# A change to a kernel

A Trainium2 kernel in raw Bass. Each change is traced through the code before it is run; then its result is given, and at the end why.

## The inputs

From the reference program:

~~~python
kernel_name = 'mk_gnn_preln_d2_gnn_r8_2a121a'
~~~

The reference program's inputs, by name, type and shape:

~~~text
x: float32 [1250, 512]
src: int32 [40000]
dst: int32 [40000]
edge_attr_64: float32 [40000, 64]
edge_weight: float32 [40000]
L0_gnn_W1: float32 [1088, 512]
L0_gnn_b1: float32 [512]
L0_gnn_W2: float32 [512, 512]
L0_gnn_b2: float32 [512]
L0_gnn_W3: float32 [1024, 512]
L0_gnn_b3: float32 [512]
L0_gnn_W4: float32 [512, 512]
L0_gnn_b4: float32 [512]
L0_gnn_gamma: float32 [512]
L0_gnn_beta: float32 [512]
L1_gnn_U: float32 [512, 64]
L1_gnn_s: float32 [64]
L1_gnn_Vt: float32 [64, 512]
L1_gnn_bias: float32 [512]
~~~

## The kernel

This version passes the check below. Parts that the changes do not touch are left out, as marked.

~~~python
import concourse.bass as bass
from concourse import mybir
from concourse.alu_op_type import AluOpType as ALU
from contextlib import ExitStack
F32 = mybir.dt.float32
F32R = mybir.dt.float32r
I32 = mybir.dt.int32
ACT = mybir.ActivationFunctionType
AX = mybir.AxisListType
P = 128
H = 512
KC = H // P
N = 1250
NCH = -(-N // P)
NP = NCH * P
NTAIL = N - (NCH - 1) * P
E = 40000
SUB = 4
G = SUB * P
NG = -(-E // G)
FULL = E // G
ETAIL = E - FULL * G
ED = 64
R = 64
WIN = 32
LN_EPS = 1e-5
XMAX = 20.0
SQ = 2.0 ** 32
LNSQ = 32 * 0.6931471805599453
HALF = [(0, 64), (64, 128)]
ZERO_DMAS = 5
M_EARLY = 6
TA = 4
TB = 3
BATCH = [(0, 2), (2, 5), (5, NCH)]
NBLK = [(0, 512), (512, 512), (1024, 256)]
NPAIR = N // 2 + 1
Q = 4
QC = NP // Q
HALFN = NP // 2
EQ = 8
EC = NP // EQ
EWIN = 16
KEYS = EQ * EWIN
HSUB = SUB // 2
SBLK = [(0, HALFN // 2), (HALFN // 2, NPAIR - HALFN // 2)]
BLK = [range(0, 4), range(4, 8), range(8, NCH)]
# ... lines 48 to 54 stand in the diff
    def __add__(self, n):
        return At(self.reg, self.const + n)
    def val(self, mult=1, add=0):
        c = self.const * mult + add
        return c if self.reg is None else self.reg * (2 * SUB * mult) + c
    def group(self, mult=1, add=0):
        c = self.const // SUB * mult + add
        return c if self.reg is None else self.reg * (2 * mult) + c
    def pair(self, mult, add=0):
        c = self.const // (2 * SUB) * mult + add
        return c if self.reg is None else self.reg * mult + c
    @property
    def j(self):
        return self.const % SUB
    @property
    def par(self):
        return self.const // SUB % 2
    def has(self, n):
        return self.reg is not None or 0 <= self.const < n
def slots(eng, first, head, tail, last, step):
    for s in range(first, head):
        step(At(None, s))
    with eng.Fori(head // (2 * SUB), tail // (2 * SUB)) as i:
        for k in range(2 * SUB):
            step(At(i, k))
    for s in range(tail, last):
        step(At(None, s))
class Work:
    def __init__(self):
        self.of = {}
    def on(self, engine):
        def keep(program):
            self.of[engine] = program
        return keep
def stages(nc, wide_i, known, prologue, edge_narrow, edge_general, node, conv_general, final):
    def run(engine, e):
        prologue.of[engine](e)
        known(e)
        span = e.value_load(wide_i[0:1, 0:1], min_val=0, max_val=NP)
        with e.If(span < WIN):
            edge_narrow.of[engine](e)
        with e.Else():
            edge_general.of[engine](e)
        node.of[engine](e)
        with e.If(span > WIN - 1):
            conv_general.of[engine](e)
        final.of[engine](e)
    with nc.Block() as blk:
        @blk.vector
        def _(e):
            run("vector", e)
        @blk.gpsimd
        def _(e):
            run("gpsimd", e)
        @blk.scalar
        def _(e):
            run("scalar", e)
        @blk.sync
        def _(e):
            run("sync", e)
        @blk.tensor
        def _(e):
            run("tensor", e)
class Chain:
    def __init__(self, s, s_gather, s_go):
        self.s, self.s_gather, self.s_go = s, s_gather, s_go
        self.n = self.g = 0
    def run(self, engine, e, steps, t=0):
        total_n = sum(by for who, by, _ in steps if who != "gather")
        total_g = sum(by for who, by, _ in steps if who == "gather")
        n, g, after_gather = self.n, self.g, False
        for who, by, step in steps:
# ... lines 127 to 150 left out
def gnn_two_layers(nc, x, src_idx, dst_rows, src_cols, dst_cols, eaT, ew_cols, W1, b1, W2, b2, W3, b3, W4, b4,
# ... lines 152 to 179 left out
    with ctx:
        pst, sb, _ = scope()
# ... lines 182 to 237 left out
            e.wait_ge(q_w3, 16)
            e.tensor_copy(W3h[:], W3raw[:]).then_inc(s_w3x, 1)
            e.wait_ge(s_w3x, 1)
            e.tensor_tensor(W3l[:], W3raw[:], W3h[:], ALU.subtract).then_inc(s_w3x, 1)
        def xpart(e, b, f):
            n0, w = BLK[b][0] * P, len(BLK[b]) * P
            if b == 0 and f == 0:
                e.wait_ge(s_w3x, 2)
            if b:
                e.wait_ge(s_t, KC * (b - 1) + f + 1)
            for c in range(KC):
                for wt, a in ((W3h, nTh), (W3h, nTl), (W3l, nTh)):
                    e.matmul(pu[f][:, 0:w], wt[:, c, f * P:(f + 1) * P], a[:, c, n0:n0 + w],
                             start=c == 0 and wt is W3h and a is nTh, stop=False, skip_group_check=True)
        est, sb, _ = scope()
        base_b = sb("base_b", [P, NG, 4])
        base_i = sb("base_i", [1, 3 * NG], I32)
        W2h = sb("W2h", [P, KC, H], F32R)
        W2raw, W2l = twice(sb, "W2l", [P, KC, H])
        b2b = sb("b2b", [P, H])
        iota_q = sb("iota_q", [P, EC])
        iota_k = sb("iota_k", [P, KEYS])
        scol8 = sb("scol8", [P, NG * SUB])
        kcol = sb("kcol", [P, NG * SUB])
        wcol_hl = sb("wcol_hl", [P, NG * SUB, 2], F32R)
        xg = [sb("xg0", [P, SUB, H], F32R), xg1]
        zero = sb("zero", [P, H])
        ident_r = sb("ident_r", [P, P], F32R)
        idx = [sb(f"idx{i}", [P, SUB], I32) for i in range(2)]
        ea = [sb(f"ea{i}", [P, G]) for i in range(2)]
        db = [sb(f"db{i}", [64, G], I32) for i in range(2)]
        q_z = sem("q_z")
        q_in = [sem(f"e_in{i}") for i in range(2)]
        q_ix = [sem(f"e_ix{i}") for i in range(2)]
        q_ga = [sem(f"e_ga{i}") for i in range(2)]
        eaW2 = sb("eaW2", [P, H], F32R)
        eaW1 = [sb(f"eaW1_{i}", [P, H], F32R) for i in range(2)]
        def zero_agg(e, i):
            e.dma_start(agg_d[i * NP // ZERO_DMAS:(i + 1) * NP // ZERO_DMAS, :].rearrange("(p c) n -> p c n", p=P),
                        zero[:].rearrange("p (c n) -> p c n", c=1).to_broadcast([P, 2, H])).then_inc(q_z, 16)
        def zero_m(e, i, landed):
            e.dma_start(M_d[i * P * EQ:(i + 1) * P * EQ, :].rearrange("(p r b) n -> p r (b n)", p=P, b=2),
                        zero[:, 0:2 * EC].rearrange("p (r n) -> p r n", r=1).to_broadcast([P, EQ // 2, 2 * EC]))\
             .then_inc(landed, 16)
        def newton(e, link, var, r, t):
            link(e.tensor_tensor(t, r, r, ALU.mult))
            link(e.tensor_tensor(t, t, var, ALU.mult))
            link(e.tensor_scalar(t, t, -0.5, 1.5, ALU.mult, ALU.add))
            link(e.tensor_tensor(r, r, t, ALU.mult))
        st, sb1, ps1 = scope()
        with st:
            xs = sb1("xs", [P, NCH, H])
            hs = xs
            w1raw, w1l = twice(sb1, "w1l", [P, 2 * KC, H])
            wcraw = sb1("wcraw", [P, H])
            b1b = sb1("b1b", [P, H])
            dsti = sb1("dsti", [NG, G], I32)
            dcoli = sb1("dcoli", [P, NG * SUB], I32)
            scoli = sb1("scoli", [P, NG * SUB], I32)
            scolf = sb1("scolf", [P, NG * SUB])
            rem = sb1("rem", [P, NG * SUB])
            wcol = sb1("wcol", [P, NG * SUB])
            win = sb1("win", [NG, 4])
            mx = sb1("mx", [NG, 2])
            span = sb1("span", [NG, 3])
            far = sb1("far", [1, 5])
            iota_i = sb1("iota_i", [P, WIN], I32)
            iota_qi = sb1("iota_qi", [P, EC], I32)
            iop_i = sb1("iop_i", [P, 1], I32)
            stats = sb1("stats", [P, NCH, 6])
            mv = sb1("mv", [P, NCH, 2])
            var = sb1("var", [P, NCH])
# ... lines 310 to 316 stand in the diff
            pT = [ps1(f"pT{i}") for i in range(2)]
            pA = [ps1(f"pA{i}") for i in range(2)]
            pB = [ps1(f"pB{i}") for i in range(TB)]
            q_x = [sem(f"q_x{i}") for i in range(len(BATCH))]
            q_dst = sem("q_dst")
            q_col = sem("q_col")
            q_w1 = [sem(f"q_w1_{i}") for i in range(2)]
            q_w2 = sem("q_w2")
            q_b1 = sem("q_b1")
            q_b2 = sem("q_b2")
            q_win = sem("q_win")
            q_winb = sem("q_winb")
            q_sa = [sem(f"q_sa{i}") for i in range(TA)]
            q_sb = [sem(f"q_sb{i}") for i in range(TB)]
            c_g = Line(sem("c_g"))
            c_v = Line(sem("c_v"))
            c_a = sem("c_a")
            c_hT = sem("c_hT")
            c_tr = sem("c_tr")
            c_hi = sem("c_hi")
            c_lo = sem("c_lo")
            c_A = sem("c_A")
            c_B = sem("c_B")
            c_ta = sem("c_ta")
            c_tb = sem("c_tb")
            c_pad = sem("c_pad")
            v = {}
            prologue = Work()
            def a_stored(e):
                for i in range(TA):
                    e.wait_ge(q_sa[i], 16 * len(range(i, NCH, TA)))
            def b_stored(e, n=NCH):
                for i in range(TB):
                    e.wait_ge(q_sb[i], 32 * len(range(i, n, TB)))
            def store_b(e, c):
                i = c % TB
                if c == 0:
                    e.wait_ge(q_b1, 16)
                e.wait_ge(c_B, c + 1)
                if c >= TB:
                    e.wait_ge(q_sb[i], 32 * (c // TB))
                e.tensor_tensor(tb[i][:], pB[i][:, :], b1b[:], ALU.add).then_inc(c_tb, 1)
                e.wait_ge(c_tb, 3 * c + 1)
                e.tensor_copy(tbh[i][:], tb[i][:]).then_inc(c_tb, 1)
                e.wait_ge(c_tb, 3 * c + 2)
                e.tensor_tensor(tbl[i][:], tb[i][:], tbh[i][:], ALU.subtract).then_inc(c_tb, 1)
            def evac(e, c):
                i = c % 2
                e.wait_ge(c_tr, c + 1)
                e.activation(nTh[:, :, c * P:(c + 1) * P], pT[i][:, :].rearrange("p (k n) -> p k n", k=KC),
                             ACT.Copy).then_inc(c_hi, 1)
                if c >= 1:
                    store_a(e, c - 1)
            def store_a(e, c):
                i = c % TA
                e.wait_ge(c_A, c + 1)
                if c >= TA:
                    e.wait_ge(q_sa[i], 16 * (c // TA))
                e.activation(ta[i][:], pA[c % 2][:, :], ACT.Copy).then_inc(c_ta, 1)
            @prologue.on("vector")
            def _(e):
                def link(ins):
                    c_v.inc(ins)
                    e.wait_ge(c_v.sem, c_v.n)
                def later():
                    e.wait_ge(c_v.sem, c_v.n)
                def variances(i):
                    c0, c1 = BATCH[i]
                    e.wait_ge(q_x[i], (16, 16, 32)[i])
                    for c in range(c0, c1):
                        c_v.inc(e.bn_stats(stats[:, c, :], xs[:, c, :]))
# ... lines 388 to 441 left out
                def bases():
# ... lines 443 to 452 left out
                    link(e.tensor_scalar(far[0:1, 3:4], far[0:1, 3:4], float(BROWS * P - WIN), float(NP), ALU.is_gt, ALU.mult))
# ... lines 454 to 535 left out
            def _(e):
                e.wait_ge(c_g.sem, 4)
                def table(c, half, bank):
                    n = 0
                    for a, w, part in ((nTh, w1h, "w1h"), (nTl, w1h, None), (nTh, w1l, "w1l")):
                        if part and c == 0:
                            e.wait_ge(c_v.sem, v[part, half])
                        if half == 0 and a is nTl:
# ... lines 544 to 614 left out
                    rows = slice(c * P, (c + 1) * P)
                    e.wait_ge(c_tb, 3 * c + 3)
                    e.dma_start(Bh_d[rows, :], tbh[c % TB][:].bitcast(F32)).then_inc(q_sb[c % TB], 16)
                    e.dma_start(Bl_d[rows, :], tbl[c % TB][:].bitcast(F32)).then_inc(q_sb[c % TB], 16)
            def settled(e):
                e.wait_ge(c_B, NCH)
                e.wait_ge(c_ta, NCH)
                e.wait_ge(c_tb, 3 * NCH)
                a_stored(e)
                b_stored(e)
                e.wait_ge(q_z, 16 * (ZERO_DMAS + M_EARLY))
                e.wait_ge(q_b2, 16)
                for i in range(2):
                    e.wait_ge(q_in[i], 48)
                    e.wait_ge(q_ga[i], 64)
        e_narrow, e_general, node, c_general, final = (Work() for _ in range(5))
        with est:
            edge_narrow(e_narrow, scope, sem, locals())
            edge_general(e_general, scope, sem, locals())
        xst, sb, _ = scope()
        with xst:
            x1 = sb("x1", [P, NCH, H])
            S = sb("S", [P, NCH, R])
            sel = sb("sel", [P, H], F32R)
            s_sum = sem("k_sum")
            q_v = sem("k_v")
            s_bhl = sem("s_bhl")
            node_stage(node, scope, sem, locals())
            conv_general(c_general, scope, sem, locals())
            final_stage(final, sem, locals())
        stages(nc, wide_i, lambda e: e.wait_ge(c_v.sem, v["wide"]), prologue, e_narrow, e_general, node, c_general, final)
def edge_narrow(work, scope, sem, k):
    ident, iota_w, iota_p, base_b, base_i, drel = (k[n] for n in ("ident", "iota_w", "iota_p", "base_b", "base_i", "drel"))
    W2h, W2l, b2b, eaW2, eaW1 = (k[n] for n in ("W2h", "W2l", "b2b", "eaW2", "eaW1"))
    iota_q, iota_k, scol8, kcol, wcol_hl, q_z, M_d = (
        k[n] for n in ("iota_q", "iota_k", "scol8", "kcol", "wcol_hl", "q_z", "M_d"))
    ident_r, ev, mev, load_w3, load_ag, split_w3x, xpart, s_fin, s_agg = (
        k[n] for n in ("ident_r", "ev", "mev", "load_w3", "load_ag", "split_w3x", "xpart", "s_fin", "s_agg"))
    load_v3, zero_m = k["load_v3"], k["zero_m"]
    xg, idx, ea, db, q_in, q_ix, q_ga = (k[n] for n in ("xg", "idx", "ea", "db", "q_in", "q_ix", "q_ga"))
    b_stored, store_b, q_b2, c_ta, c_tb = (k[n] for n in ("b_stored", "store_b", "q_b2", "c_ta", "c_tb"))
    A_d, Bh_d, Bl_d, agg_d, eaT, src_idx, dst_rows = (k[n] for n in ("A_d", "Bh_d", "Bl_d", "agg_d", "eaT", "src_idx", "dst_rows"))
    PRE_AHEAD = 5
    ACT_MSG = 1
    DVE_PRE = 4
    DVE_MSG = 2
    SEG_LAG = 3
    PREP_AHEAD = (9, 8, 6)
    GATHER_AHEAD = {2: (10, (0,)), 3: (9, (1,)), 0: (8, (2,)), 1: (7, (3,))}
    EV_LAG = 7
    ACC_LAG = 8
    ONE_LAG = 2
    ACCS = 2
    MBUF = 2 * SUB
    ADJ_AHEAD = 1
    ADJ_EV_LAG = 4
    ADJ_LAG = {2: (6, 0), 0: (8, 1)}
    BACK = 2
    FIRST, LOOP0 = -10, 16
    LOOP1 = 4 * FULL - 16
    LAST = 4 * NG + EV_LAG + 2
    PRES = 4 * NG
    MSGS = 4 * FULL + 1
    assert (LOOP1 - LOOP0) % 8 == 0 and G * FULL + ETAIL == E and 0 < ETAIL <= P
    st, sb, ps = scope()
    with st:
        M1 = [sb(f"M1_{i}", [P, G], F32R) for i in range(2)]
        M2 = [sb(f"M2_{i}", [P, G], F32R) for i in range(2)]
        hTh = [sb(f"hTh{i}", [P, KC, G], F32R) for i in range(2)]
        hTl = [sb(f"hTl{i}", [P, KC, G], F32R) for i in range(2)]
        rp = [sb(f"rp{i}", [P, G]) for i in range(2)]
        rm = [sb(f"rm{i}", [P, H]) for i in range(2)]
        tp = [sb(f"tp{i}", [P, G]) for i in range(2)]
        tm = [sb(f"tm{i}", [P, H]) for i in range(MBUF)]
        oh = [sb(f"oh{i}", [P, SUB, WIN]) for i in range(2)]
        so = [sb(f"so{i}", [P, EC], F32R) for i in range(2)]
        khl = [sb(f"khl{i}", [P, 2, KEYS], F32R) for i in range(2)]
        bp = [ps(f"bp{i}") for i in range(2)]
        pm = ps("pm")
        bm = [ps(f"bm{i}") for i in range(4)]
        bs = ps("bs")
        start_bank = bp + [pm, bs]
        start_r = rp + rm
        start_t = tp + tm[0:2]
        q_win = [sem(f"e_win{i}") for i in range(2)]
        q_acc = sem("e_acc")
        s_go = sem("e_go")
        s_prep = sem("e_prep")
        s_oh = sem("e_oh")
        s_pre = sem("e_pre")
        s_msg = sem("e_msg")
        s_seg = sem("e_seg")
        a_pre = sem("a_pre")
        v_sq = sem("v_sq")
        a_msg = sem("a_msg")
        v_pre = sem("v_pre")
        g_pre = sem("g_pre")
        s_ealow = sem("e_ealow")
        v_msg = sem("v_msg")
        v_bias = sem("v_bias")
        a_ev = sem("a_ev")
        v_adj = sem("v_adj")
        s_adj = sem("e_adj")
        a_adj = sem("a_adj")
        q_adj = sem("e_adjq")
        q_zlate = sem("e_zlate")
        s_ev = sem("e_ev")
        ORDER = [(0, 0), (1, 0), (0, 2), (2, 0), (0, 3), (1, 2), (3, 0), (1, 3), (2, 2), (2, 3), (3, 2), (3, 3)]
        def first(u):
            return u.reg is None and u.const < SUB
        def second(u):
            return u.reg is None and SUB <= u.const < SUB + 2
        def pick(u, start, steady):
            return start[u.const] if first(u) else steady[u.const % 2]
        def free(u):
            return u.val(2, 1 - 2 * SUB) if second(u) else u.val(2, 1 - 2 * BACK)
        def exps(u, k):
            if first(u):
                return ORDER.index((u.const, k)) + 1
            return u.val(3, {0: 1, 2: 2, 3: 3}[k])
        def tail(u):
            return u.reg is None and u.const >= 4 * FULL
        def wait(e, s, val):
            if not (isinstance(val, int) and val < 1):
                e.wait_ge(s, val)
        def rows(e, p, b):
            e.dma_start(eaW1[p][0:32, :].bitcast(F32), Bh_d[bass.ds(b, WIN), :]).then_inc(q_win[p], 16)
            e.dma_start(eaW1[p][32:64, :].bitcast(F32), Bl_d[bass.ds(b, WIN), :]).then_inc(q_win[p], 16)
        def copy(e, p, n):
            e.dma_start(M1[p][64:128, 0:n].bitcast(F32), M2[p][64:128, 0:n].bitcast(F32)).then_inc(q_win[p], 16)
        @work.on("sync")
        def _(e):
            def inputs(u):
                p, n = u.par, ETAIL if tail(u) else G
                wait(e, q_ga[p], u.pair(64, 0))
                e.dma_start(idx[p][:], src_idx[bass.ds(u.group(), 1), :, :].rearrange("a p s -> (a p) s"))\
                 .then_inc(q_ix[p], 16)
                wait(e, s_ealow, u.group(1, -1))
                for a, b in HALF:
                    e.dma_start(ea[p][a:b, 0:n], eaT[:, bass.ds(u.group(G), n)]).then_inc(q_in[p], 16)
                e.dma_start(db[p][:, 0:n], dst_rows[bass.ds(u.group(), 1), 0:n].to_broadcast([64, n]))\
                 .then_inc(q_in[p], 16)
            def window(u):
                p, n = u.par, ETAIL if tail(u) else G
                b = e.value_load(base_i[0:1, bass.ds(u.group(3), 1)], min_val=0, max_val=NP - WIN)
                wait(e, s_pre, u.val(1, -4))
                rows(e, p, b)
                e.wait_ge(s_prep, u.group(2, 1))
                copy(e, p, n)
            def loads(u):
                inputs(u)
                window(u)
            e.wait_ge(s_pre, 1)
            inputs(At(None, 8))
            for i in range(M_EARLY, NCH):
                zero_m(e, i, q_zlate)
            b_stored(e)
            window(At(None, 8))
            loads(At(None, 12))
            with e.Fori(2, FULL // 2) as i:
                loads(At(i, 0))
                loads(At(i, 4))
            load_w3(e)
            loads(At(None, 4 * FULL))
            e.wait_ge(s_pre, 4 * FULL)
            load_v3(e)
            e.wait_ge(q_acc, 16 * ACCS * EARLY[0])
            load_ag(e, 0)
            e.wait_ge(q_acc, 16 * ACCS * EARLY[1])
        @work.on("gpsimd")
        def _(e):
            def gather(u, ts):
                p, r = u.par, ETAIL if tail(u) else P
                if 0 in ts:
                    e.wait_ge(q_ix[p], u.pair(16, 16))
                    wait(e, s_pre, u.val(1, -4))
                e.sem_inc(s_go, 1)
                for t in ts:
                    e.indirect_dma_start(out=xg[p][0:r, t, :].bitcast(F32), out_offset=None, in_=A_d,
                                         in_offset=bass.IndirectOffsetOnAxis(ap=idx[p][0:r, t:t + 1], axis=0))\
# ... lines 795 to 801 stand in the diff
                e.tensor_tensor(hTl[p][:, j, 0:w], pick(u, start_t, tp)[:, 0:w], hTh[p][:, j, 0:w], ALU.subtract)\
                 .then_inc(g_pre, 1)
            def base(u):
                return e.value_load(base_i[0:1, bass.ds(u.group(3), 1)], min_val=0, max_val=NP - WIN)
            def accumulate(u, a, b):
                if a == 0:
                    e.wait_ge(s_ev, u.group(1, 1))
                wait(e, q_acc, u.group(16 * ACCS, 16 * a))
                if a:
                    e.sem_inc(s_go, 1)
                e.dma_start(agg_d[bass.ds(b, WIN), :], ev[u.par][a * WIN:(a + 1) * WIN, :], accum_op=ALU.add)\
                 .then_inc(q_acc, 16)
            def adjacency(u, half):
                b = e.value_load(base_i[0:1, bass.ds(u.group(3, 1 + half), 1)], min_val=0, max_val=NP - EWIN)
                if half == 0:
                    e.wait_ge(a_adj, u.group(1, 1))
                wait(e, q_adj, u.group(32, 16 * half))
                if half:
                    e.sem_inc(s_go, 1)
                e.dma_start(M_d[bass.ds(b * EQ, KEYS), :], mev[u.par][:, half * EC:(half + 1) * EC], accum_op=ALU.add)\
                 .then_inc(q_adj, 16)
            def step(s):
                if (s + DVE_PRE).has(PRES):
                    low(s + DVE_PRE)
                if s.j in GATHER_AHEAD:
                    ahead, ts = GATHER_AHEAD[s.j]
                    u = s + ahead
                    if u.reg is None and u.const == 4 * FULL:
                        ts = tuple(t for t in ts if t == 0)
                    if s.reg is None and s.const in (-2, -1):
                        ts = (0, 1) if s.const == -1 else ()
                    if ts and u.has(MSGS) and not (u.reg is None and u.const < 2 * SUB):
                        gather(u, ts)
                q = s + -ACC_LAG
                if q.j == 1 and q.has(4 * FULL):
                    if q.reg is None and q.const == 1:
                        e.wait_ge(q_z, 16 * (ZERO_DMAS + M_EARLY))
                    held[0] = base(q)
                    accumulate(q, 0, held[0])
                if s.j in ADJ_LAG:
                    lag, half = ADJ_LAG[s.j]
                    if (s + -lag).has(4 * FULL):
                        if half == 0 and s.reg is None and s.const == lag:
                            e.wait_ge(q_z, 16 * (ZERO_DMAS + M_EARLY))
                            e.wait_ge(q_zlate, 16 * (NCH - M_EARLY))
                        adjacency(s + -lag, half)
                if q.j == 3 and q.has(4 * FULL):
                    accumulate(q, 1, held[0])
            held = [None]
            slots(e, FIRST, LOOP0, LOOP1, LAST, step)
            held[0] = base(At(None, 4 * FULL))
            accumulate(At(None, 4 * FULL), 0, held[0])
            adjacency(At(None, 4 * FULL), 0)
            e.wait_ge(q_acc, 16 * (ACCS * FULL + 1))
            e.wait_ge(q_adj, 16 * (2 * FULL + 1))
            e.sem_inc(s_agg, 1)
        @work.on("tensor")
        def _(e):
            def gathered(u):
                j, p, w, bank = u.j, u.par, ETAIL if tail(u) else G, pick(u, start_bank, bp)
                if not first(u):
                    e.wait_ge(v_pre, free(u))
                if j == 0:
                    e.wait_ge(q_ga[p], u.pair(64, 16 if tail(u) else 64))
                for t in range(SUB if w == G else 1):
                    r = min(P, w)
                    e.matmul(bank[:, t * P:t * P + r].bitcast(F32R), xg[p][0:r, t, j * P:(j + 1) * P], ident_r[0:r, 0:r],
                             start=t == 0, stop=False, is_transpose=True, skip_group_check=True)
            def products(u):
                j, p, w, bank = u.j, u.par, ETAIL if tail(u) else G, pick(u, start_bank, bp)
                if j == 0:
                    e.wait_ge(q_win[p], u.pair(48, 48))
# ... lines 874 to 878 left out
            def msg(u):
# ... lines 880 to 882 left out
                for c in range(KC):
                    if j == 0:
                        e.wait_ge(g_pre, u.val(1, c + 1))
                    for a, w in ((hTh, W2h), (hTl, W2h), (hTh, W2l)):
                        last = e.matmul(bank[0:r, :], a[p][:, c, j * P:j * P + r], w[:, c, :], start=False,
                                        stop=c == KC - 1 and w is W2l, skip_group_check=True)
                last.then_inc(s_msg, 1)
            def adjacency(u):
                i, r, half = u.const % 2, ETAIL if tail(u) else P, pm[:, u.j // HSUB * EC:(u.j // HSUB + 1) * EC]
                if u.j == 0:
                    wait(e, a_adj, u.group())
                e.wait_ge(v_adj, u.val(2, 2))
                e.matmul(half, khl[i][0:r, 0, :], so[i][0:r, :], start=u.j % HSUB == 0, stop=False, skip_group_check=True)
                e.matmul(half, khl[i][0:r, 1, :], so[i][0:r, :], start=False, stop=u.j % HSUB == HSUB - 1 or tail(u),
                         skip_group_check=True).then_inc(s_adj, 1)
            def seg(u):
                p, last, r = u.par, tail(u), ETAIL if tail(u) else P
                n = 1 if last else SUB
                first = u + (1 - n)
# ... lines 902 to 904 left out
                for j in range(n):
                    m = e.matmul(bs[j * WIN:(j + 1) * WIN, :], oh[p][0:r, j, :], tm[(first.const + j) % MBUF][0:r, :],
                                 start=True, stop=True)
                m.then_inc(s_seg, 1)
            def step(s):
                if (s + PRE_AHEAD).has(PRES):
                    gathered(s + PRE_AHEAD)
                    products(s + PRE_AHEAD)
                if s.has(MSGS):
                    msg(s)
                    adjacency(s)
                q = s + -SEG_LAG
                if (q.j == SUB - 1 and q.has(4 * FULL)) or (q.reg is None and q.const == 4 * FULL):
                    seg(q)
                if s.reg is None and s.const in (MSGS, MSGS + 1):
                    xpart(e, 0, s.const - MSGS)
            e.wait_ge(c_tb, 3 * (NCH - 2) + 1)
            for j in range(SUB):
                gathered(At(None, j))
            for j in range(SUB):
                products(At(None, j))
# ... lines 926 to 928 left out
            e.wait_ge(v_msg, MSGS)
            e.wait_ge(a_adj, NG)
        @work.on("scalar")
        def _(e):
            def pre_chain(u, k):
                w = ETAIL if tail(u) else G
                t = pick(u, start_r, rp)[:, 0:w]
                if k == 0:
                    if not first(u):
# ... lines 938 to 946 left out
            def msg_chain(m, k):
                r = ETAIL if tail(m) else P
                t = rm[m.const % 2][0:r, :]
# ... lines 950 to 961 left out
            def adjacency(u):
                e.wait_ge(s_adj, u.val(1, 1 if tail(u) else SUB))
                wait(e, q_adj, u.group(32, -32))
                n = EC if tail(u) else 2 * EC
                e.activation(mev[u.par][:, 0:n], pm[:, 0:n], ACT.Copy).then_inc(a_adj, 1)
# ... lines 967 to 970 left out
            def step(s):
                u, m, q, g = s + PRE_AHEAD, s + -ACT_MSG, s + -EV_LAG, s + -ADJ_EV_LAG
                for pre, k in ((1, 0), (0, 0), (0, 1), (1, 2), (0, 2), (1, 3), (0, 3)):
                    if pre and u.has(PRES):
                        pre_chain(u, k)
                    if not pre and m.has(MSGS):
                        msg_chain(m, k)
                    if not pre and k == 0 and g.j == 0 and g.has(MSGS):
                        adjacency(g)
                    if not pre and k == 0 and q.j == 0 and q.has(4 * FULL):
# ... lines 981 to 986 left out
            b_stored(e, BROWS)
            rows(e, 0, b[0])
            rows(e, 1, b[1])
            for j, k in ORDER:
                pre_chain(At(None, j), k)
            slots(e, SUB - PRE_AHEAD, LOOP0, LOOP1, LAST, step)
        @work.on("vector")
        def _(e):
            def prep(u, k):
                p, n, gs = u.par, ETAIL if tail(u) else G, bass.ds(u.group(), 1)
                if k == 0:
                    e.wait_ge(q_in[p], u.pair(48, 48))
                    wait(e, s_pre, u.val(1, -4))
                    e.tensor_copy(M2[p][:, 0:n], ea[p][:, 0:n]).then_inc(s_prep, 1)
                elif k == 2:
                    e.wait_ge(s_prep, u.group(2, 1))
                    e.tensor_tensor(M2[p][0:64, 0:n], ea[p][0:64, 0:n], M2[p][0:64, 0:n], ALU.subtract)\
                     .then_inc(s_ealow, 1)
                else:
                    e.tensor_scalar(M1[p][0:64, 0:n], db[p][:, 0:n], base_b[0:64, gs, 0], iota_p[0:64, :],
                                    ALU.subtract, ALU.is_equal).then_inc(s_prep, 1)
            def onehot(u):
                n = 1 if tail(u) else SUB
                wait(e, s_seg, u.group(1, -1))
                e.tensor_tensor(oh[u.par][:, 0:n, :],
                                iota_w[:].rearrange("p (s w) -> p s w", s=1).to_broadcast([P, n, WIN]),
                                drel[:, bass.ds(u.val(), n)].rearrange("p (s w) -> p s w", w=1).to_broadcast([P, n, WIN]),
                                ALU.is_equal).then_inc(s_oh, 1)
            def square(u):
                w = ETAIL if tail(u) else G
                t = pick(u, start_r, rp)[:, 0:w]
                e.wait_ge(a_pre, exps(u, 0))
                e.scalar_tensor_tensor(t, t, 2.0 * SQ, t, ALU.add, ALU.mult).then_inc(v_sq, 1)
            def pre(u, k):
                w, p, j = ETAIL if tail(u) else G, u.par, u.j
                t = pick(u, start_t, tp)[:, 0:w]
                if k == 0:
                    e.wait_ge(a_pre, exps(u, 3))
                    if not first(u):
                        e.wait_ge(g_pre, u.val(1, 1 - SUB if second(u) else -1))
                    e.scalar_tensor_tensor(t, pick(u, start_r, rp)[:, 0:w], 1.0, pick(u, start_bank, bp)[:, 0:w],
                                           ALU.subtract, ALU.mult).then_inc(v_pre, 1)
                    return
                e.wait_ge(v_pre, u.val(2, 1))
                if j == 0:
                    wait(e, s_msg, u.val(1, -4))
                e.tensor_copy(hTh[p][:, j, 0:w], t).then_inc(v_pre, 1)
            def msg(m):
                r = ETAIL if tail(m) else P
                wait(e, s_seg, m.group(1, -1))
                e.wait_ge(a_msg, m.val(4, 4))
                e.scalar_tensor_tensor(tm[m.const % MBUF][0:r, :], rm[m.const % 2][0:r, :], 1.0, bm[m.j][0:r, :],
                                       ALU.subtract, ALU.mult).then_inc(v_msg, 1)
            def bias(m):
                e.wait_ge(v_msg, m.val(1, 1))
                e.tensor_copy(bm[m.j][:, :], b2b[:]).then_inc(v_bias, 1)
            def adjacency(u):
                i, r, c = u.const % 2, ETAIL if tail(u) else P, bass.ds(u.val(), 1)
                wait(e, s_adj, u.val(1, -1))
                e.tensor_scalar(so[i][0:r, :], iota_q[0:r, :], scol8[0:r, c], None, ALU.is_equal).then_inc(v_adj, 1)
                e.scalar_tensor_tensor(khl[i][0:r, :, :],
                                       iota_k[0:r, :].rearrange("p (a k) -> p a k", a=1).to_broadcast([r, 2, KEYS]),
                                       kcol[0:r, c],
                                       wcol_hl[0:r, c, :].rearrange("p a (h k) -> p (a h) k", k=1).bitcast(F32)
                                       .to_broadcast([r, 2, KEYS]), ALU.is_equal, ALU.mult).then_inc(v_adj, 1)
            def evac(u):
                n = ACCS * WIN
                if tail(u):
                    e.wait_ge(s_seg, u.group(1, 1))
                    wait(e, q_acc, u.group(16 * ACCS, -16 * ACCS))
                    e.tensor_copy(ev[u.par][0:WIN, :], bs[0:WIN, :]).then_inc(s_ev, 1)
                    return
                e.wait_ge(a_ev, u.group(1, 1))
                e.tensor_tensor(ev[u.par][:], bs[n:2 * n, :], ev[u.par][:], ALU.add).then_inc(s_ev, 1)
            def step(s):
                u, m, v, f = s + DVE_PRE, s + -DVE_MSG, s + PRE_AHEAD, s + -(DVE_MSG + 1)
                if u.has(PRES):
                    pre(u, 0)
                if v.has(PRES):
                    square(v)
                if u.has(PRES):
                    pre(u, 1)
                if s.reg is None and s.const == 0:
                    prep(At(None, 2 * SUB), 0)
                for k in range(3):
# ... lines 1072 to 1085 stand in the diff
                    evac(q)
                if s.reg is None and s.const == MSGS - 3:
                    split_w3x(e)
            def biases(j):
# ... lines 1090 to 1112 stand in the diff
            for j in range(1, SUB):
                pre(u[j], 0)
                pre(u[j], 1)
            square(u[4])
            b_stored(e)
            slots(e, 0, LOOP0, LOOP1, LAST, step)
def edge_general(work, scope, sem, k):
    A_d, Bh_d, Bl_d, agg_d, eaT, src_cols, dst_cols, W1, W2, b2, dcol, ident, row_bcast = (
        k[n] for n in ("A_d", "Bh_d", "Bl_d", "agg_d", "eaT", "src_cols", "dst_cols", "W1", "W2", "b2", "dcol",
                       "ident", "row_bcast"))
    q_z, load_w3, load_ag, split_w3x, xpart, s_fin, s_agg = (
        k[n] for n in ("q_z", "load_w3", "load_ag", "split_w3x", "xpart", "s_fin", "s_agg"))
    load_v3, zero_m, settled, store_b = k["load_v3"], k["zero_m"], k["settled"], k["store_b"]
    st, sb, ps = scope()
    with st:
        idx_all = sb("g_idx_all", [P, 2, NG * SUB], I32)
        idx = sb("g_idx", [P, 2], I32)
        xa = sb("g_xa", [P, H])
        xb = sb("g_xb", [P, 2, H])
        ea = sb("g_ea", [ED, P])
        we = sb("g_we", [ED, H])
        w2 = sb("g_w2", [P, KC, H])
        b2b = sb("g_b2b", [P, H])
        rho = sb("g_rho", [P, H])
        t = sb("g_t", [P, H])
        tT = sb("g_tT", [P, KC, P])
        iota_i = sb("g_iota_i", [P, NP], I32)
        iota_n = sb("g_iota_n", [P, NP])
        oh = sb("g_oh", [P, NP])
        agg = sb("g_agg", [P, NCH, H])
        px, pT = ps("g_px"), ps("g_pT")
        pa = [ps(f"g_pa{i}") for i in range(NCH // 2)]
        q_k = sem("g_k")
        q_agg = sem("g_out")
        q_zrest = sem("g_zrest")
        s_out = sem("g_done")
        chain = Chain(sem("g_s"), sem("g_ga"), sem("g_go"))
        def one(op, *args, **kw):
            return lambda e, s: op(e)(*args, **kw).then_inc(s, 1)
        def mish():
            act = lambda e: e.activation
            return [("scalar", 1, one(act, rho[:], xa[:], ACT.Exp)),
                    ("scalar", 1, one(act, rho[:], rho[:], ACT.Square, bias=SQ, scale=SQ)),
                    ("scalar", 1, one(act, rho[:], rho[:], ACT.Ln, bias=0.5, scale=0.5 / (SQ * SQ))),
                    ("scalar", 1, one(act, rho[:], rho[:], ACT.Exp, scale=-1.0)),
                    ("vector", 1, one(lambda e: e.scalar_tensor_tensor, t[:], rho[:], 1.0, xa[:], ALU.subtract, ALU.mult))]
        def setup(e, s):
            e.wait_ge(q_k, 5 * 16)
            e.tensor_copy(iota_n[:], iota_i[:]).then_inc(s, 1)
            e.tensor_scalar(w2[:], w2[:], -1.0, None, ALU.mult).then_inc(s, 1)
            e.memset(agg[:], 0.0).then_inc(s, 1)
            e.memset(xa[:], 0.0).then_inc(s, 1)
        start = [("gpsimd", 1, one(lambda e: e.iota, iota_i[:], pattern=[[1, NP]], base=0, channel_multiplier=0)),
                 ("vector", 4, setup)]
        def subtile(i, r):
            def copy_idx(e, s):
                e.tensor_copy(idx[:], idx_all[:, :, bass.ds(i, 1)].rearrange("p a b -> p (a b)")).then_inc(s, 1)
            def gather(e, s):
                for dst, tab, col in ((xa[0:r, :], A_d, 0), (xb[0:r, 0, :], Bh_d, 1), (xb[0:r, 1, :], Bl_d, 1)):
                    e.indirect_dma_start(out=dst, out_offset=None, in_=tab, in_offset=bass.IndirectOffsetOnAxis(
                        ap=idx[0:r, col:col + 1], axis=0)).then_inc(s, 16)
            def load_ea(e, s):
                e.dma_start(ea[:, 0:r], eaT[:, bass.ds(i * P, r)]).then_inc(s, 16)
            def transposes(e, s):
                for c in range(KC):
                    last = e.transpose(pT[:, c * P:(c + 1) * P], t[:, c * P:(c + 1) * P], ident[:])
                last.then_inc(s, 1)
            def messages(e, s):
                for c in range(KC):
                    last = e.matmul(px[:, :], tT[:, c, :], w2[:, c, :], start=c == 0, stop=c == KC - 1)
                last.then_inc(s, 1)
            def products(half):
# ... lines 1185 to 1276 left out
    st, sb, _ = scope()
# ... lines 1278 to 1803 left out
def conv_general(work, scope, sem, k):
    S, Sh_d, Sl_d, src_cols, dst_cols, ew_cols, sums, s_sum = (
        k[n] for n in ("S", "Sh_d", "Sl_d", "src_cols", "dst_cols", "ew_cols", "sums", "s_sum"))
    st, sb, ps = scope()
    with st:
# ... lines 1809 to 1862 left out
        def subtile(i, r, first=False, last=False):
# ... lines 1864 to 1879 left out
            def onehot(e, s):
                e.tensor_scalar(so[0:r, :], iota_n[0:r, 0:NPAIR], scol[0:r, bass.ds(i, 1)], None, ALU.is_equal)\
                 .then_inc(s, 1)
            def scatter(e, s):
                for odd in range(2):
                    for b, (c0, w) in enumerate(SBLK):
                        m = e.matmul(pc[odd][b][:, 0:w], ghl[0:r, odd, :], so[0:r, c0:c0 + w], start=first, stop=last,
                                     skip_group_check=True)
                m.then_inc(s, 1)
            return [("vector", 1, copy_idx), ("gather", 32, gather), ("vector", 1, add), ("vector", 2, weigh),
                    ("vector", 1, hi), ("vector", 1, lo), ("vector", 1, onehot), ("tensor", 1, scatter)]
        def program(engine, e):
            prelude(engine, e)
            chain.n = chain.g = 0
            chain.run(engine, e, subtile(0, P, first=True))
# ... lines 1895 to 2011 left out
~~~

## The check

Each version is built for the chip and then run in the instruction-level simulator with its race detector on. The run must end, and the outputs must be finite and agree with the reference within bounds. A version can fail by a data race, a semaphore race, a deadlock, NaN or inf, wrong values, a read of memory that it has not written, or a refusal by the build. The simulator fills memory that was never written with NaN and refuses most reads of bytes that still belong to an earlier tile.

## Change 1, to the kernel above

~~~diff
--- before.py
+++ after.py
@@ -48,7 +48,7 @@
 NB = len(BLK)
 MSPLIT = [2, 4, 4]
 EARLY = [64, 75]
-BROWS = 6
+BROWS = 4
 class At:
     def __init__(self, reg, const):
         self.reg, self.const = reg, const
@@ -310,7 +310,7 @@
             lnv = sb1("lnv", [P, NCH])
             tmp = sb1("tmp", [P, NCH])
             tb = [sb1(f"tb{i}", [P, H]) for i in range(TB)]
-            sb1("room", [P, 160])
+            sb1("room", [P, 80])
             tbh = [sb1(f"tbh{i}", [P, H], F32R) for i in range(TB)]
             tbl = [sb1(f"tbl{i}", [P, H], F32R) for i in range(TB)]
             ps1("spare")
@@ -795,7 +795,7 @@
                      .then_inc(q_ga[p], 16)
             def low(u):
                 w, p, j = ETAIL if tail(u) else G, u.par, u.j
-                if first(u):
+                if first(u) or (u.reg is None and u.const == SUB):
                     e.wait_ge(v_pre, u.val(2, 2))
                 else:
                     e.wait_ge(v_adj, u.val(2, 2 * (ADJ_AHEAD - DVE_PRE + 1)))
@@ -1072,14 +1072,14 @@
                     g = s + PREP_AHEAD[k]
                     if g.j == 0 and g.has(4 * NG):
                         prep(g, k)
-                if (s + ADJ_AHEAD).has(MSGS):
+                if (s + ADJ_AHEAD).has(MSGS) and not (s.reg is None and s.const == 0):
                     adjacency(s + ADJ_AHEAD)
                 if f.has(MSGS - SUB):
                     bias(f)
                 if m.has(MSGS):
                     msg(m)
                 h = s + -ONE_LAG
-                if h.j == 0 and h.has(MSGS):
+                if h.j == 0 and h.has(MSGS) and not (h.reg is None and h.const <= SUB):
                     onehot(h)
                 q = s + -(EV_LAG + 2)
                 if q.j == 0 and q.has(MSGS):
@@ -1090,23 +1090,30 @@
                 e.tensor_copy(bm[j][:, :], b2b[:]).then_inc(v_bias, 1)
             for c in range(NCH):
                 store_b(e, c)
-                if c in (1, 2, 3):
-                    prep(At(None, 0), c - 1)
-                if c in (4, 5, 6):
-                    prep(At(None, SUB), c - 4)
-                if c == 7:
+                if c == 0:
                     e.wait_ge(q_b2, 16)
                     e.wait_ge(c_ta, NCH)
                     biases(0)
-                if c == 8:
+                if c == 1:
                     biases(1)
-            biases(2)
-            adjacency(At(None, 0))
-            biases(3)
+                if c in (1, 2, 3):
+                    prep(At(None, 0), c - 1)
+                if c == 2:
+                    onehot(At(None, 0))
+                if c in (4, 5, 6):
+                    prep(At(None, SUB), c - 4)
+                if c == 4:
+                    onehot(At(None, SUB))
+                if c == 5:
+                    adjacency(At(None, 0))
+                if c == 7:
+                    adjacency(At(None, 1))
             u = [At(None, j) for j in range(SUB + 1)]
             square(u[0])
             square(u[1])
+            biases(2)
             square(u[2])
+            biases(3)
             pre(u[0], 0)
             pre(u[0], 1)
             square(u[3])
~~~

### Trace

1. The hunks, in order.
 - `BROWS` goes from 6 to 4. It feeds the `far[0:1, 3:4]` threshold and the scalar queue's `b_stored(e, BROWS)`.
 - `room` goes from 160 to 80 floats. `tbh` and `tbl` move down 320 bytes per partition.
 - `low(u)` for u = 4 waits on `v_pre` instead of `v_adj`.
 - Vector `step` skips `adjacency(1)` at s = 0 and skips `onehot` for h = 0 and h = 4.
 - In the vector start, `biases(0)` and `biases(1)` move to c = 0 and 1. `onehot(0)` and `onehot(4)` move to c = 2 and 4, and `adjacency(0)` and `adjacency(1)` to c = 5 and 7. `biases(2)` and `biases(3)` go among the squares.

2. BROWS. The threshold becomes `float(BROWS * P - WIN)` = 480, so an accepted base reads rows up to 511, which is chunks 0 to 3. `b_stored(e, 4)` waits for `q_sb[0]` 64 (c = 0, 3), `q_sb[1]` 32 (c = 1) and `q_sb[2]` 32 (c = 2). Could a later store meet the wait for `q_sb[1]` early? The c = 4 store needs `c_tb` at 15, and `store_b(4)` first waits `q_sb[1]` at 32, so those increments are ordered. For `q_sb[0]`, `store_b(6)` waits 64 in the same way. A larger base sets the flag that steers to the general path; the lines that fill `far` are left out. The row count and the threshold agree.

3. Space overlay. `onehot(0)` now writes `oh[0]` while `tbl` is still being written and stored, so the addresses must not meet. Both scopes are taken to start at the same base above the `est` tiles.
 - Narrow: M1 4096, M2 4096, hTh 16384, hTl 16384, rp, rm and tp 4096 each, tm 16384. `oh` therefore starts at 69632, `so` at 70656, and `khl` runs from 71936 to 73984.
 - Prologue unpadded, with `twice` taken as one buffer: xs 20480, w1 16384, wcraw, b1b and dsti 2048 each, five column tiles of 1264, and small tiles of 1268, giving 50596. Then tb 6144, room 320, tbh 6144 and tbl 6144 end at 69348.
 - With every tile rounded to 32 bytes, tb starts at 50880, tbh at 57344, and tbl ends at exactly 69632.

 Either way `oh` begins at or after the end of `tbl`. With the old room the rounded end was 69952, which would have met `oh[0]`; the shrink is what permits the move. Its other effect is on `tbh`, now starting at 57344, the end of `tm[1]`. `start_t` uses `tp` and `tm[0:2]`, so the early `pre` writes stay below it. `tm[2]` onward is written by `msg`, after `b_stored(e)`. No new overlap appears, and `so` and `khl` lie above everything.

4. PSUM banks. Prologue order is spare, pT0, pT1, pA0, pA1, pB0, pB1, pB2. Narrow order is bp0, bp1, pm, bm0 to bm3, bs. So bm0 and bm1 are pA0 and pA1, bm2 and bm3 are pB0 and pB1, and bs is pB2. The Trainium skill (PSUM page) states that two engines on one bank and quadrant at once raise an error. `biases(0)` writes pA0 at c = 0 after `e.wait_ge(c_ta, NCH)`, so all ten A evacuations, and the matmuls before them, are complete. `biases(2)` and `biases(3)` follow `store_b(9)` and `store_b(7)`, the last readers of pB0 and pB1. The order of `v_bias` increments stays 0, 1, 2, 3.

5. Can the earlier `c_ta` wait deadlock? After `store_b(0)` vector stops until A(9) is evacuated. Tensor's B(4) must wait for `store_b(1)`, since pB has three banks. If tensor ran A and B chunk by chunk, A(5) would sit behind B(4). The table order is left out. The printed lines still bound it: scalar runs `store_a(c - 1)` inside `evac(c)`, so evac(9) follows `store_a(7)`, hence A(7). The low parts `nTl` appear to come from vector in its prologue (the lines are left out), which ends before any `store_b`. If so, B(3), which needs `store_b(0)`, comes after A(7), or the version before would have hung. A table stream that has done A(0) to A(7) first most plausibly does A(8) and A(9) too. The same argument places the A(3) store before the B(2) store. What remains is a small doubt over A(8), A(9) and the place where `q_b2`'s load is issued.

6. `low(4)`. The old wait was `v_adj >= 8 - 4 = 4`, met by `adjacency(1)`, which used to follow `pre(4)` in step 0. With `adjacency(1)` early, that value would prove nothing. The new wait is `v_pre >= 10`: `pre(0)` to `pre(3)` give 8 and `pre(4)` gives 9 and 10. For u = 5 the wait is `v_adj >= 6`, from `adjacency(2)` in step 1, after `pre(5)` in that step. A middle trip u = 20 asks 36, from `adjacency(17)` in step 16, after `pre(20)`. The replaced ordering is restored.

7. `adjacency(0)` and `adjacency(1)` on vector write `so[0]`, `khl[0]` and `so[1]`, `khl[1]`. Their `s_adj` waits are for -1 and 0 and are skipped, and both slots are fresh. At s = 1, `adjacency(2)` waits `s_adj >= 1`. Does an early `v_adj` let tensor write `pm` too soon, while it is start bank 2? Tensor `adjacency(0)` follows `msg(0)`, whose four `g_pre` waits need `low(3)`, hence `v_pre` at 8, so `pre(2)` has read `pm`. Closed by `e.wait_ge(g_pre, u.val(1, c + 1))`.

8. `onehot(0)` and `onehot(4)` wait for `s_seg` at -1 and 0, so not at all. They fill `oh[0]` and `oh[1]`, giving `s_oh` 1 then 2. The first loop call is h = 8 at s = 10, waiting `s_seg >= 1`. None is doubled or lost. `drel`, `scol8`, `kcol` and `wcol_hl` are now read earlier. Their writers are left out; `prep(0, 1)` already used `base_b` at c = 2.

9. Squares with `biases(2)` between them: `square(2)` waits `a_pre` at 4, produced from (0,0), (1,0), (0,2), (2,0). These need at most `square(0)`, and no scalar start step shown needs `v_bias`. There is no cycle.

10. Weighing. No printed line shows a fault. The riskiest new access is the early `oh[0]` write beside `tbl`, closed by `sb1("room", [P, 80])`, which puts the end of `tbl` no higher than 69632. The earlier `c_ta` wait is the remaining doubt, as a hang, and is largely bounded by the evacuation order. The forecast is that the version passes.

Verdict before the run: it passes the check (chance of passing: 83 in 100).

### Result

The version passed the check. It also gave the right result on a Trainium2 chip.

## Why change 1 passed

A near version read memory that it had not written, or went out of bounds:

~~~text
RuntimeError: Attempt to read data for sbuf tensor tbl2 (id: 91) accessed memory that's potentially conflicting with
  - oh0 (line 161, 
~~~

From that version to this one:

~~~diff
--- before.py
+++ after.py
@@ -311,5 +311,5 @@
             tmp = sb1("tmp", [P, NCH])
             tb = [sb1(f"tb{i}", [P, H]) for i in range(TB)]
-            sb1("room", [P, 160])
+            sb1("room", [P, 80])
             tbh = [sb1(f"tbh{i}", [P, H], F32R) for i in range(TB)]
             tbl = [sb1(f"tbl{i}", [P, H], F32R) for i in range(TB)]
@@ -687,5 +687,4 @@
         tp = [sb(f"tp{i}", [P, G]) for i in range(2)]
         tm = [sb(f"tm{i}", [P, H]) for i in range(MBUF)]
-        sb("room2", [P, 32])
         oh = [sb(f"oh{i}", [P, SUB, WIN]) for i in range(2)]
         so = [sb(f"so{i}", [P, EC], F32R) for i in range(2)]
~~~

The deciding rule is in the message: bytes of `tbl2` may not be read once `oh0` has been written over them. `onehot(At(None, 0))` now runs at c = 2, before `b_stored(e)`, so `Bl_d` stores can still read `tbl`.

With 32-byte rounding, `tb` starts at 50880 and ends at 57024. `sb1("room", [P, 80])` takes that to 57344, and `tbh` and `tbl` end at 69632. The narrow tiles before `oh` also sum to 69632, so `oh[0]` begins exactly where `tbl` ends. The lower edge is as tight: `tbh` starts at 57344, where `tm[1]` ends, and `pre` writes `tm[0:2]` before `b_stored(e)`.

The near version had `room` at 160, putting the end of `tbl` at 69952, and `room2`, putting `oh[0]` at 69760. The last 192 bytes of `tbl2` lay under `oh0`, as the message says; the reader is likely the store to `Bl_d`. The shrink of `room` removes the overlap; dropping `room2` then leaves exact contact.

The kernel before the change overlapped by 320 bytes, but there `onehot` for slot 0 ran inside `slots(...)`, after `b_stored(e)`.

The trace in hindsight. The forecast was right. Step 3 decided it: it named the `tbl` and `oh[0]` pair, both ends at 69632, and the 69952 that the old `room` would give. Step 3 left rounded and unrounded sums open. The near run settles this: unrounded, `tbl` would end at 69668, below 69760, with no conflict, whereas rounding gives 69952. Step 5 rested on the left-out table order and guessed that A(8) and A(9) do not wait behind B(4); the pass and the chip run show no hang. Step 8's early reads of `drel`, `scol8`, `kcol` and `wcol_hl` also rested on left-out writers, and the pass reported no race there.

To carry over. When a write into an overlaid scope moves ahead of the wait that drains the old scope's stores, add up both scopes with the allocator's rounding and check both edges of each tile still being stored.
